# State-to-output (C) products of the leading token groups on the fp32 path, with the fp16 state split and its semaphore counts shifted to match

A Trainium2 kernel in raw Bass, reviewed for correctness before it was run.

## The reference

~~~python
import numpy as np
import jax
import jax.numpy as jnp
def _softmax(x, axis=-1):
    return jax.nn.softmax(x, axis=axis)
def _gelu(x):
    return jax.nn.gelu(x, approximate=True)
def _silu(x):
    return jax.nn.silu(x)
def _sigmoid(x):
    return jax.nn.sigmoid(x)
def _layernorm(x, axis=-1, eps=1e-05):
    m = jnp.mean(x, axis=axis, keepdims=True)
    v = jnp.var(x, axis=axis, keepdims=True)
    return (x - m) / jnp.sqrt(v + eps)
def _scatter_add(tgt, idx, src, axis=0):
    return tgt.at[idx].add(src)
def _segment_sum(src, seg, n):
    return jax.ops.segment_sum(src, seg, n)
kernel_name = 'mk_seq_postln_d1_jaxref_r4_f06ab0'
def setup_inputs(seed: int=0):
    np.random.seed(seed)
    _w = jnp.asarray
    def _L0_attn_setup():
        import jax, jax.numpy as jnp
        import numpy as np
        D_MODEL = 256
        D_STATE = 128
        BATCH = 16
        SEQ = 512
        LN_EPS = 1e-05
        key = jax.random.key(seed)
        ks = jax.random.split(key, 4)
        x = jax.random.normal(ks[0], (BATCH, SEQ, D_MODEL), dtype=jnp.float32)
        A = jax.random.normal(ks[1], (D_STATE, D_STATE), dtype=jnp.float32) * 0.01
        B = jax.random.normal(ks[2], (D_STATE, D_MODEL), dtype=jnp.float32) * 0.01
        C = jax.random.normal(ks[3], (D_MODEL, D_STATE), dtype=jnp.float32) * 0.01
        D = jnp.ones((D_MODEL,), dtype=jnp.float32)
        gamma = jnp.ones((D_MODEL,), dtype=jnp.float32)
        beta = jnp.zeros((D_MODEL,), dtype=jnp.float32)
        return {'x': x, 'A': A, 'B': B, 'C': C, 'D': D, 'gamma': gamma, 'beta': beta}
    _L0_attn_in = _L0_attn_setup()
    def _L0_ffn_setup():
        import jax, jax.numpy as jnp
        import numpy as np
        B, S, H = (2, 1024, 256)
        I = 128
        E = 8
        TOPK = 2
        NGROUP = 2
        TOPK_GROUP = 1
        ROUTED_SCALE = 1.0
        def _silu(x):
            return x * jax.nn.sigmoid(x)
        key = jax.random.key(seed)
        ks = jax.random.split(key, 9)
        def w(k, shape, s=0.05):
            return jax.random.normal(k, shape, dtype=jnp.float32) * s
        return {'hidden_states': jax.random.normal(ks[0], (B, S, H), dtype=jnp.float32), 'router_weight': w(ks[1], (E, H)), 'correction_bias': w(ks[2], (E,)), 'w_gate': w(ks[3], (E, H, I)), 'w_up': w(ks[4], (E, H, I)), 'w_down': w(ks[5], (E, I, H)), 'sw_gate': w(ks[6], (H, I)), 'sw_up': w(ks[7], (H, I)), 'sw_down': w(ks[8], (I, H))}
    _L0_ffn_in = _L0_ffn_setup()
    _d = {'L0_attn_x': _L0_attn_in['x'], 'L0_attn_A': _L0_attn_in['A'], 'L0_attn_B': _L0_attn_in['B'], 'L0_attn_C': _L0_attn_in['C'], 'L0_attn_D': _L0_attn_in['D'], 'L0_attn_gamma': _L0_attn_in['gamma'], 'L0_attn_beta': _L0_attn_in['beta'], 'L0_ffn_router_weight': _L0_ffn_in['router_weight'], 'L0_ffn_correction_bias': _L0_ffn_in['correction_bias'], 'L0_ffn_w_gate': _L0_ffn_in['w_gate'], 'L0_ffn_w_up': _L0_ffn_in['w_up'], 'L0_ffn_w_down': _L0_ffn_in['w_down'], 'L0_ffn_sw_gate': _L0_ffn_in['sw_gate'], 'L0_ffn_sw_up': _L0_ffn_in['sw_up'], 'L0_ffn_sw_down': _L0_ffn_in['sw_down']}
    _x0 = _d['L0_attn_x']
    _d['L0_attn_x'] = jax.random.normal(jax.random.fold_in(jax.random.key(seed), 1), (2, 2048, 256), dtype=_x0.dtype)
    del _x0
    return _d
def reference(L0_attn_x, L0_attn_A, L0_attn_B, L0_attn_C, L0_attn_D, L0_attn_gamma, L0_attn_beta, L0_ffn_router_weight, L0_ffn_correction_bias, L0_ffn_w_gate, L0_ffn_w_up, L0_ffn_w_down, L0_ffn_sw_gate, L0_ffn_sw_up, L0_ffn_sw_down):
    def _L0_attn_ref(x, A, B, C, D, gamma, beta):
        import jax, jax.numpy as jnp
        import numpy as np
        D_MODEL = 256
        D_STATE = 128
        BATCH = 16
        SEQ = 512
        LN_EPS = 1e-05
        bsz, seq, dm = x.shape
        xB = jnp.einsum('bsd,nd->bsn', x, B)
        def step(state, xb_t):
            state = jnp.tanh(state @ A.T + xb_t)
            return (state, state)
        init = jnp.zeros((bsz, A.shape[0]), dtype=x.dtype)
        _, states = jax.lax.scan(step, init, jnp.swapaxes(xB, 0, 1))
        states = jnp.swapaxes(states, 0, 1)
        out = jnp.einsum('bsn,dn->bsd', states, C) + D * x
        y = out + x
        mu = jnp.mean(y, axis=-1, keepdims=True)
        var = jnp.mean(jnp.square(y - mu), axis=-1, keepdims=True)
        return (y - mu) * jax.lax.rsqrt(var + LN_EPS) * gamma + beta
    def _L0_ffn_ref(hidden_states, router_weight, correction_bias, w_gate, w_up, w_down, sw_gate, sw_up, sw_down):
        import jax, jax.numpy as jnp
        import numpy as np
        B, S, H = (2, 1024, 256)
        I = 128
        E = 8
        TOPK = 2
        NGROUP = 2
        TOPK_GROUP = 1
        ROUTED_SCALE = 1.0
        def _silu(x):
            return x * jax.nn.sigmoid(x)
        b, s, h = hidden_states.shape
        x = hidden_states.reshape(-1, h)
        logits = x @ router_weight.T
        scores = jax.nn.sigmoid(logits)
        scores_for_choice = scores + correction_bias[None, :]
        e_per_g = E // NGROUP
        group_scores = jax.lax.top_k(scores_for_choice.reshape(-1, NGROUP, e_per_g), 2)[0].sum(-1)
        group_idx = jax.lax.top_k(group_scores, TOPK_GROUP)[1]
        group_mask = jax.nn.one_hot(group_idx, NGROUP, dtype=scores.dtype).sum(1)
        score_mask = jnp.repeat(group_mask, e_per_g, axis=1)
        masked = jnp.where(score_mask > 0, scores_for_choice, 0.0)
        topk_idx = jax.lax.top_k(masked, TOPK)[1]
        topk_w = jnp.take_along_axis(scores, topk_idx, axis=1)
        topk_w = topk_w / (topk_w.sum(-1, keepdims=True) + 1e-20)
        topk_w = topk_w * ROUTED_SCALE
        comb = (jax.nn.one_hot(topk_idx, E, dtype=x.dtype) * topk_w[..., None]).sum(1)
        g = jnp.einsum('th,ehi->tei', x, w_gate)
        u = jnp.einsum('th,ehi->tei', x, w_up)
        y = jnp.einsum('tei,eih->teh', _silu(g) * u, w_down)
        routed = jnp.einsum('teh,te->th', y, comb).reshape(b, s, h)
        shared = _silu(hidden_states @ sw_gate) * (hidden_states @ sw_up) @ sw_down
        return routed + shared
    x = L0_attn_x
    x = _layernorm(x + _L0_attn_ref(x, L0_attn_A, L0_attn_B, L0_attn_C, L0_attn_D, L0_attn_gamma, L0_attn_beta), axis=-1)
    x = _layernorm(x + _L0_ffn_ref(x, L0_ffn_router_weight, L0_ffn_correction_bias, L0_ffn_w_gate, L0_ffn_w_up, L0_ffn_w_down, L0_ffn_sw_gate, L0_ffn_sw_up, L0_ffn_sw_down), axis=-1)
    return x
_drawn_inputs = setup_inputs
def setup_inputs(seed=0):
    import zlib
    import numpy as np
    out = dict(_drawn_inputs(seed))
    spreads = {'L0_attn_D': (1.0, 0.2), 'L0_attn_gamma': (1.0, 0.2), 'L0_attn_beta': (0.0, 0.1)}
    factors = {'L0_attn_A': 8.0, 'L0_attn_B': 6.224, 'L0_attn_C': 5.965}
    for name, (base, spread) in spreads.items():
        noise = np.random.default_rng([zlib.crc32(name.encode()), seed]).standard_normal(out[name].shape)
        drawn = base * np.exp(spread * noise) if base else spread * noise
        out[name] = jnp.asarray(drawn.astype(out[name].dtype))
    for name, factor in factors.items():
        out[name] = (out[name] * factor).astype(out[name].dtype)
    return out
~~~

## The kernel before

This version passed the check below.

Parts that the change does not touch are left out, as marked.

~~~python
from contextlib import ExitStack
import concourse.bass as bass
from concourse import mybir
ALU = mybir.AluOpType
ACT = mybir.ActivationFunctionType
F32 = mybir.dt.float32
F16 = mybir.dt.float16
I32 = mybir.dt.int32
AX_X = mybir.AxisListType.X
RMAX = bass.bass_isa.ReduceOp.max
P = 128
LN_EPS = 1e-5
MET = 2.0 ** -20
def ssm_moe_kernel(nc, x, A, B, C, D, gamma, beta, router_weight, correction_bias,
                   w_gate, w_up, w_down, sw_gate, sw_up, sw_down, comb_dram, out):
    NB, S, DM = x.shape
    NS = A.shape[0]
    E, _, I = w_gate.shape
    KT = DM // P
    L = NB * S // P
    NCH = P // NB
    WARM = 4
    T4 = 4
    G = L // T4
    GT = T4 * P
    E1 = E + 1
    EPG = E // 2
    assert NS == P and I == P and DM == 2 * P and L % (2 * T4) == 0
    XS = 2.0 ** 11
    WTOP = 14
    with ExitStack() as ctx:
        def sb(name, shape, dt=F32):
            return ctx.enter_context(nc.sbuf_tensor(name, shape, dt))
        def sem(name):
            return ctx.enter_context(nc.semaphore(name))
# ... lines 36 to 51 left out
        AT = sb("AT", [P, NS])
        BT = sb("BT", [P, KT, NS])
        CT = sb("CT", [P, KT, P])
# ... lines 55 to 101 left out
        bank = [ctx.enter_context(nc.psum_tensor(f"bank{i}", [P, 512], F32)) for i in range(8)]
# ... lines 103 to 116 left out
        skip_done, res_done = sem("skip_done"), sem("res_done")
        wmax_part, wmax_known, wstep, weights_ready = sem("wmax_part"), sem("wmax_known"), sem("wstep"), sem("weights_ready")
        w_high = [sem(f"w_high{i}") for i in range(5)]
        def ahead_sems(prefix):
            names = ("c_done y1_done st1_done mv1_done scaled1 z1_done st2_done mv2_done x2_ready "
                     "rstd1_ready rstd2_ready x2_turned x2_high x2_low logits_done th_done choice_step route_step").split()
            return {name: sem(prefix + name) for name in names}
        main, again = ahead_sems(""), ahead_sems("again_")
        again_up, again_rstd_step = sem("again_up"), sem("again_rstd_step")
        states_high, states_low, rstd_step, rstd3_ready = sem("states_high"), sem("states_low"), sem("rstd_step"), sem("rstd3_ready")
        comb_turned, combT_ready, comb_written = sem("comb_turned"), sem("combT_ready"), sem("comb_written")
        comb_in = [sem(f"comb_in{e}") for e in range(E)]
        up_done, silu_done, gu_done, h_done, h_high, h_low, down_done = (
            sem("up_done"), sem("silu_done"), sem("gu_done"), sem("h_done"),
            sem("h_high"), sem("h_low"), sem("down_done"))
        last_down = sem("last_down")
        z2_done, st3_done, mv3_done, out_ready, out_sent = (
            sem("z2_done"), sem("st3_done"), sem("mv3_done"), sem("out_ready"), sem("out_sent"))
        x_dram = x.rearrange("b s d -> (b s) d").rearrange("(p l) d -> p l d", l=L)
        out_dram = out.rearrange("b s d -> (b s) d").rearrange("(p l) d -> p l d", l=L)
        chunks = [L // T4 - 1] + list(range(L // T4 - 1))
        pairs = [c * T4 // 2 + j for c in chunks for j in range(T4 // 2)]
        WEIGHT_LOADS = [
            (w_gate.rearrange("e (k p) i -> p (e k) i", p=P), wg[:, 1:E1, :, :].rearrange("p e k i -> p (e k) i"),
             sw_gate.rearrange("(k p) i -> p k i", p=P), wg[:, 0, :, :]),
            (w_up.rearrange("e (k p) i -> p (e k) i", p=P), wu[:, 1:E1, :, :].rearrange("p e k i -> p (e k) i"),
             sw_up.rearrange("(k p) i -> p k i", p=P), wu[:, 0, :, :]),
            (w_down.rearrange("e i d -> i e d"), wd[:, 1:E1, :], sw_down, wd[:, 0, :])]
        NVEC = 3
        FIRST = 2
        HALVES = 2 * (len(pairs) - FIRST)
        PE_AT = {1: (0, 0), 2: (0, 1), 4: (1, 0), 5: (1, 1), 16: (4, 0), 17: (4, 1), 20: (5, 0), 21: (5, 1),
                 24: (6, 0), 25: (6, 1)}
        ACT_AT = {18: 5, 22: 6, 26: 7}
        UP_FROM = 26
        NUP = 2 * 3 * KT
        CHOICE_STEPS, STEPS = 10, 6
        block = ctx.enter_context(nc.Block())
        @block.sync
        def _(sp):
            def load_x(n):
                parts = [(0, 2, x_in[chunks[n]]), (2, 4, x_rest)] if n == 0 else [(0, 4, x_in[chunks[n]])]
                for t0, t1, arrived in parts:
                    part = slice(chunks[n] * T4 + t0, chunks[n] * T4 + t1)
                    sp.dma_start(xres[:, part, :], x_dram[:, part, :]).then_inc(arrived, 16)
            def load_weights(i):
                routed, to_routed, shared, to_shared = WEIGHT_LOADS[i]
                sp.dma_start(to_routed, routed).then_inc(w_in[i], 16)
                sp.dma_start(to_shared, shared).then_inc(w_in[i], 16)
            sp.dma_start(A_sb[:, :], A).then_inc(AB_in, 16)
            sp.dma_start(B_sb[:, :], B).then_inc(AB_in, 16)
            load_x(0)
            load_x(1)
            sp.dma_start(C_sb[:, :, :], C.rearrange("(k p) n -> p k n", p=P)).then_inc(Cr_in, 16)
            sp.dma_start(rw_sb[:, :], router_weight).then_inc(Cr_in, 16)
            sp.dma_start(D_bc[:, :], D.partition_broadcast(P)).then_inc(D_in, 16)
            load_x(2)
            load_weights(0)
            load_x(3)
            load_x(4)
            load_weights(1)
            load_x(5)
            load_weights(2)
            load_x(6)
            sp.dma_start(gamma_bc[:, :], gamma.partition_broadcast(P)).then_inc(vecs_in, 16)
            sp.dma_start(beta_bc[:, :], beta.partition_broadcast(P)).then_inc(vecs_in, 16)
            sp.dma_start(cbias_bc[:, :], correction_bias.partition_broadcast(P)).then_inc(vecs_in, 16)
# ... lines 184 to 187 left out
            def spread_comb(g):
# ... lines 189 to 192 left out
                for e in range(E):
                    if not isinstance(g, int):
                        sp.wait_ge(h_done, (g - 1) * E + (e + 1))
                    sp.dma_start(comb_all[:, e, :], comb_dram[e, bass.ds(g * GT, GT)].partition_broadcast(P)
# ... lines 197 to 205 left out
        def _(pe):
# ... lines 207 to 227 left out
            def drive(s, tile):
                if s % 2 == 0 and s < 2 * FIRST:
                    pe.wait_ge(xT_first, s + 2)
                elif s % 2 == 0 and s < L:
                    pe.wait_ge(xT_done, s - 2 * FIRST + 2)
                for k in range(KT):
                    pe.matmul(ps_scan[s % 2][:, 0:P], BT[:, k, :], xT[:, k, tile, :], start=(k == 0), stop=False)
            def scan_step(s, tiles, before):
                if s:
                    pe.wait_ge(scan_tanh, s)
                pe.matmul(ps_scan[s % 2][:, 0:P], AT[:, :], before, start=False, stop=True).then_inc(scan_mm, 1)
                if s + 1 < len(tiles):
                    drive(s + 1, tiles[s + 1])
            for n in range(FIRST):
                for k in range(KT):
                    turn_x(n, k)
            pe.wait_ge(AB_done, 1)
            pe.wait_ge(seed_clear, 2)
            seeds = seed[:, :, :].rearrange("p b c -> p (b c)")
            tiles = list(range(L - WARM, L)) + 2 * list(range(L))
            drive(0, tiles[0])
            for s in range(WARM + L):
                scan_step(s, tiles, seeds if s in (0, WARM) else run_state[:, (s - 1) % 2, :])
                if s < HALVES:
                    turn_x(FIRST + s // 2, s % 2)
                if s == WARM:
                    turn_Cr()
            def piece(e, g, par, sems, halves=(0, 1)):
                for half in halves:
                    if e in (0, 1):
                        if half == 0 and e == 1:
                            pe.wait_ge(sems["y1_done"], g * 2 + 1)
                        elif half == 0 and (not isinstance(g, int) or g):
                            pe.wait_ge(sems["th_done"], g)
                        elif half == 0:
                            pe.wait_ge(Cr_done, 2)
                        dst = ps_misc[:, half * DM:(half + 1) * DM]
                        t = 2 * e + half
                        if isinstance(g, int) and g == 0:
                            last = pe.matmul(dst, states[:, t, :], CT[:, :, :].rearrange("p k d -> p (k d)"),
                                             start=True, stop=True)
                        else:
                            pe.wait_ge(states_low, g)
                            for m, (ps, pc) in enumerate(((0, 0), (0, 1), (1, 0))):
                                last = pe.matmul(dst, states16[:, ps, t, :], C16[:, pc, :, :].rearrange("p k d -> p (k d)"),
                                                 start=(m == 0), stop=(m == 2))
                        last.then_inc(sems["c_done"], 1)
                    elif e in (4, 5):
                        if half == 0 and e == 4:
                            pe.wait_ge(sems["x2_ready"], g * T4 + 2)
                        elif half == 0:
                            pe.wait_ge(sems["x2_low"], g * 2 + 1)
                        for j in range(2):
                            pe.transpose(ps_misc[:, (half * 2 + j) * P:(half * 2 + j + 1) * P],
                                         x2[:, par, 2 * (e - 4) + j, half * P:(half + 1) * P],
                                         ident[:, :]).then_inc(sems["x2_turned"], 1)
                    elif e == 6:
                        if half == 0:
                            pe.wait_ge(sems["x2_low"], g * 2 + 2)
                        for t in (2 * half, 2 * half + 1):
                            n = 0
                            for px, pw in ((0, 0), (0, 1), (1, 0)):
                                for k in range(KT):
                                    last = pe.matmul(ps_misc[:, t * E:(t + 1) * E], x2T[:, par, px, k, t * P:(t + 1) * P],
                                                     rw16[:, pw, k, :], start=(n == 0), stop=(n == 3 * KT - 1))
                                    n += 1
                            last.then_inc(sems["logits_done"], 1)
            def up_products(e, par, b, of=range(NUP)):
                for n in of:
                    ps, w = ((ps_g[b], wg16), (ps_u[b], wu16))[n // (NUP // 2)]
                    m = n % (NUP // 2)
                    pw, px = ((0, 0), (0, 1), (1, 0))[m % 3]
                    last = pe.matmul(ps[:, :], w[:, pw, e, m // 3, :], x2T[:, par, px, m // 3, :],
                                     start=(m == 0), stop=(m == NUP // 2 - 1))
                return last
            def up(g, e, par, b):
                n = g * E1 + e
                if not isinstance(n, int) or n >= 2:
                    pe.wait_ge(gu_done, n - 1)
                if e == 0:
                    pe.wait_ge(main["x2_low"], g * 2 + 2)
                up_products(e, par, b).then_inc(up_done, 1)
            def early_up(n):
                last = up_products(n // NUP, 0, n // NUP, of=(n % NUP,))
                if n % NUP == NUP - 1:
                    last.then_inc(up_done, 1)
            n_up = 0
            for i in range(L):
                s = WARM + L + i
                scan_step(s, tiles, seeds if i == 0 else states[:, i - 1, :])
                if i in PE_AT:
                    e, half = PE_AT[i]
                    piece(e, 0, 0, main, halves=(half,))
                if i == UP_FROM:
                    pe.wait_ge(weights_ready, 4)
                if i >= UP_FROM:
                    for n in (n_up, n_up + 1):
                        early_up(n)
                    n_up += 2
            for n in range(n_up, 2 * NUP):
                early_up(n)
            pe.wait_ge(met_known, 1)
            runs_met = pe.value_load(met[0:1, 0:1], min_val=0, max_val=1)
            with pe.If(runs_met == 0):
                with pe.Fori(0, NCH) as c:
                    with pe.Fori(0, L // 2) as l:
                        for j in range(2):
                            for k in range(KT):
                                pe.matmul(ps_scan[j][:, 0:NB], BT[:, k, :],
                                                 xT[:, k, l * 2 + j, :].rearrange("p (b c) -> p c b", b=NB)[:, c, :],
                                                 start=(k == 0), stop=False)
                            pe.wait_ge(fb_tanh, c * L + l * 2 + (j + 1))
                            pe.matmul(ps_scan[j][:, 0:NB], AT[:, :], fb_state[:, 1 - j, :],
                                      start=False, stop=True).then_inc(fb_mm, 1)
                pe.wait_ge(fb_kept, NCH * L)
                for e in range(E1):
                    piece(e, 0, 0, again)
                for e in range(2):
                    up_products(e, 0, e).then_inc(again_up, 1)
                pe.wait_ge(again["route_step"], STEPS)
            def turn_comb(g):
                pe.wait_ge(main["route_step"], (g + 1) * STEPS)
                if not isinstance(g, int) or g:
                    pe.wait_ge(combT_ready, g)
                for t in range(T4):
                    last = pe.transpose(ps_comb[0:E, t * P:(t + 1) * P], comb[:, t, :], ident[:, :])
                last.then_inc(comb_turned, 1)
            def down_product(e, t, m, start=False):
                ph, pw = ((0, 0), (0, 1), (1, 0))[m]
                return pe.matmul(ps_y[t // 2][:, (t % 2) * DM:(t % 2 + 1) * DM],
                                 h16[:, e % 3, ph, t * P:(t + 1) * P], wd16[:, pw, e, :],
                                 start=start, stop=(e == E1 - 1 and m == 2), skip_group_check=True)
            def down(g, e):
                pe.wait_ge(h_low, g * E1 + (e + 1))
                if e == 0 and (not isinstance(g, int) or g):
                    pe.wait_ge(z2_done, 2 * g)
                for t in range(T4):
                    for m in range(3):
                        last = down_product(e, t, m, start=(e == 0 and t % 2 == 0 and m == 0))
                last.then_inc(down_done, 1)
            def group(g, par, first=False, final=False):
                for e in range(E1):
                    b = (par + e) % 2
                    if e < E1 - 1:
                        if e or not first:
                            up(g, e + 1, par, 1 - b)
                    elif not final:
                        up(g + 1, 0, 1 - par, 1 - b)
                        turn_comb(g + 1)
                    if e:
                        down(g, e - 1)
                    elif not first:
                        down(g - 1, E1 - 1)
                    if not final:
                        piece(e, g + 1, 1 - par, main)
            turn_comb(0)
            pe.wait_ge(weights_ready, 5)
            group(0, 0, first=True)
            group(1, 1)
            with pe.Fori(1, G // 2 - 1) as two:
                group(two * 2, 0)
                group(two * 2 + 1, 1)
            group(G - 2, 0)
            group(G - 1, 1, final=True)
            pe.wait_ge(h_high, G * E1)
            for t in range(T4):
                for m in range(2):
                    down_product(E1 - 1, t, m)
            pe.wait_ge(h_low, G * E1)
            for t in range(T4):
                down_product(E1 - 1, t, 2).then_inc(last_down, 1)
        @block.scalar
        def _(act):
            def piece(e, g, par, sems):
                if e in (5, 6):
                    half = e - 5
                    act.wait_ge(sems["x2_turned"], g * 8 + 4 * (half + 1))
                    nc.scalar.activation(
                        x2T[:, par, 0, :, half * 2 * P:(half + 1) * 2 * P],
                        ps_misc[:, :].rearrange("p (k t) -> p k t", k=KT), ACT.Copy, scale=XS).then_inc(sems["x2_high"], 1)
                elif e == 7:
                    act.wait_ge(sems["logits_done"], (g + 1) * T4)
                    if not isinstance(g, int) or g:
                        act.wait_ge(sems["choice_step"], g * CHOICE_STEPS)
                    nc.scalar.activation(th[:, :, :], ps_misc[:, 0:T4 * E].rearrange("p (t e) -> p t e", t=T4),
                                         ACT.Tanh, scale=l_un[:, 0:1]).then_inc(sems["th_done"], 1)
            act.wait_ge(seed_clear, 1)
            nc.scalar.activation(act_warm[:, :], seed[:, 0, 0:1], ACT.Silu)
# ... lines 416 to 443 left out
                            nc.scalar.activation(states[:, l * 2 + j, :].rearrange("p (b c) -> p c b", b=NB)[:, c, :],
                                                 ps_scan[j][:, 0:NB], ACT.Tanh).then_inc(fb_kept, 1)
                            nc.scalar.activation(fb_state[:, j, :], ps_scan[j][:, 0:NB], ACT.Tanh).then_inc(fb_tanh, 1)
                for e in range(E1):
                    piece(e, 0, 0, again)
                act.wait_ge(again_up, 2)
            def silu(g, e, b):
                n = g * E1 + e
                act.wait_ge(up_done, n + 1)
                if not isinstance(n, int) or n >= 2:
                    act.wait_ge(gu_done, n - 1)
                nc.scalar.activation(sg[:, b, :], ps_g[b][:, :], ACT.Silu, scale=g_un[:, 0:1]).then_inc(silu_done, 1)
            def high(g, e, b):
                n = g * E1 + e
                if e:
                    act.wait_ge(h_done, g * E + e)
                else:
                    act.wait_ge(gu_done, n + 1)
                if not isinstance(n, int) or n >= 3:
                    act.wait_ge(down_done, n - 2)
                nc.scalar.activation(h16[:, e % 3, 0, :], h[:, b, :], ACT.Copy).then_inc(h_high, 1)
            def copy_comb(g):
                act.wait_ge(comb_turned, g + 1)
                if not isinstance(g, int) or g:
                    act.wait_ge(comb_written, g * 16)
                nc.scalar.activation(combT[:, :], ps_comb[0:E, 0:GT], ACT.Copy).then_inc(combT_ready, 1)
            def group(g, par, first=False, final=False):
                for e in range(E1):
                    silu(g, e, (par + e) % 2)
                    if e == 0 and first:
                        copy_comb(0)
                    if e == 0 and not final:
                        act.wait_ge(main["c_done"], (g + 1) * T4)
                        nc.scalar.activation(states16[:, 0, :, :], states[:, bass.ds((g + 1) * T4, T4), :],
                                             ACT.Copy, scale=XS).then_inc(states_high, 1)
                    if e == 7 and not final:
                        piece(e, g + 1, 1 - par, main)
                    elif e == 8 and not final:
                        copy_comb(g + 1)
                    high(g, e, (par + e) % 2)
                    if e < 7 and not final:
                        piece(e, g + 1, 1 - par, main)
            group(0, 0, first=True)
            group(1, 1)
            with act.Fori(1, G // 2 - 1) as two:
                group(two * 2, 0)
                group(two * 2 + 1, 1)
            group(G - 2, 0)
            group(G - 1, 1, final=True)
        @block.vector
        def _(dve):
            nc.vector.memset(seed[:, :, :], 0.0).then_inc(seed_clear, 1)
            nc.vector.memset(fb_state[:, :, :], 0.0).then_inc(seed_clear, 1)
            dve.wait_ge(AB_turned, 1)
            nc.vector.tensor_copy(AT[:, :], ps_mats[0][:, 0:P])
            nc.vector.tensor_copy(BT[:, :, :].rearrange("p k n -> p (k n)"), ps_mats[0][:, P:(KT + 1) * P]).then_inc(AB_done, 1)
            UN = 2.0 ** -WTOP / XS
            HS = 2.0 ** 15 / (DM * DM * 4)
            WEIGHTS = [
                (0, wg[:, :, :, :].rearrange("p e k i -> p (e k i)"), wg16[:, :, :, :, :].rearrange("p a e k i -> p a (e k i)")),
                (1, wu[:, :, :, :].rearrange("p e k i -> p (e k i)"), wu16[:, :, :, :, :].rearrange("p a e k i -> p a (e k i)")),
                (2, rwT[:, :, :].rearrange("p k e -> p (k e)"), rw16[:, :, :, :].rearrange("p a k e -> p a (k e)")),
                (3, wd[:, :, :].rearrange("p e d -> p (e d)"), wd16[:, :, :, :].rearrange("p a e d -> p a (e d)")),
# ... lines 507 to 527 left out
            def split(i):
# ... lines 529 to 531 left out
                nc.vector.scalar_tensor_tensor(parts[:, 1, :], flat, wscale[:, i:i + 1], parts[:, 0, :],
                                               ALU.mult, ALU.subtract).then_inc(weights_ready, 1)
            for n in range(FIRST):
                for k in range(KT):
                    dve.wait_ge(xT_turned, 2 * n + k + 1)
                    nc.vector.tensor_copy(xT[:, k, pairs[n] * 2:pairs[n] * 2 + 2, :].rearrange("p j c -> p (j c)"),
                                          ps_xT[2 * n + k][:, 0:2 * P]).then_inc(xT_first, 1)
            dve.wait_ge(Cr_turned, 1)
            nc.vector.tensor_copy(rwT[:, :, :].rearrange("p k n -> p (k n)"),
                                  ps_mats[1][:, KT * P:KT * P + KT * E]).then_inc(Cr_done, 1)
            nc.vector.tensor_copy(CT[:, :, :].rearrange("p k n -> p (k n)"),
                                  ps_mats[1][:, 0:KT * P]).then_inc(Cr_done, 1)
            dve.wait_ge(Cr_done, 2)
            greatest(2)
            greatest(4)
            for i in (0, 1, 3):
                dve.wait_ge(w_in[min(i, 2)], 16 * 2)
                greatest(i)
            scales()
            for i in (0, 1, 3, 2):
                split(i)
            def stats(k, g, src, st_sem, mv_sem, t0, t1):
                for t in range(t0, t1):
                    nc.vector.bn_stats(st[:, k, t, :], src(t)).then_inc(st_sem, 1)
                dve.wait_ge(st_sem, g * T4 + t1)
                nc.vector.memset(carrier[:, :], 0.0)
                for t in range(t0, t1):
                    nc.vector.bn_aggr(mv[:, k, t, :], st[:, k, t, :]).then_inc(mv_sem, 1)
            def piece(e, g, par, sems):
                if e in (1, 2):
                    e -= 1
                    dve.wait_ge(sems["c_done"], g * T4 + 2 * (e + 1))
                    dst, sums = y1[:, 2 * e:2 * e + 2, :], ps_misc[:, :].rearrange("p (j d) -> p j d", j=2)
                    skip = xskip[:, bass.ds(g * T4 + 2 * e, 2), :]
                    if isinstance(g, int) and g == 0:
                        nc.vector.tensor_tensor(dst, sums, skip, ALU.add).then_inc(sems["y1_done"], 1)
                    else:
                        nc.vector.scalar_tensor_tensor(dst, sums, c_un[:, 0:1], skip, ALU.mult, ALU.add
                                                       ).then_inc(sems["y1_done"], 1)
                    dve.wait_ge(sems["y1_done"], g * 2 + (e + 1))
                    stats(0, g, lambda t: y1[:, t, :], sems["st1_done"], sems["mv1_done"], 2 * e, 2 * e + 2)
                    dve.wait_ge(sems["mv1_done"], g * T4 + 2 * (e + 1))
                    for t in (2 * e, 2 * e + 1):
                        nc.vector.scalar_tensor_tensor(y1[:, t, :], y1[:, t, :], mv[:, 0, t, 0:1], gamma_bc[:, :],
                                                       ALU.subtract, ALU.mult).then_inc(sems["scaled1"], 1)
                elif e == 3:
                    dve.wait_ge(sems["rstd1_ready"], g + 1)
                    for t in range(T4):
                        dve.wait_ge(sems["scaled1"], g * T4 + (t + 1))
                        nc.vector.scalar_tensor_tensor(y1[:, t, :], y1[:, t, :], rstd[:, 0, 1, t:t + 1],
                                                       xres[:, g * T4 + t, :], ALU.mult, ALU.add).then_inc(sems["z1_done"], 1)
                    dve.wait_ge(sems["z1_done"], (g + 1) * T4)
                    stats(1, g, lambda t: y1[:, t, :], sems["st2_done"], sems["mv2_done"], 0, T4)
                elif e == 4:
                    dve.wait_ge(sems["rstd2_ready"], g + 1)
                    dve.wait_ge(sems["mv2_done"], (g + 1) * T4)
                    for t in range(T4):
                        nc.vector.tensor_scalar(x2[:, par, t, :], y1[:, t, :], mv[:, 1, t, 0:1],
                                                rstd[:, 1, 1, t:t + 1], ALU.subtract, ALU.mult).then_inc(sems["x2_ready"], 1)
                elif e in (5, 6):
                    half = e - 5
                    dve.wait_ge(sems["x2_high"], g * 2 + half + 1)
                    nc.vector.scalar_tensor_tensor(
                        x2T[:, par, 1, :, half * 2 * P:(half + 1) * 2 * P],
                        ps_misc[:, :].rearrange("p (k t) -> p k t", k=KT), XS,
                        x2T[:, par, 0, :, half * 2 * P:(half + 1) * 2 * P], ALU.mult, ALU.subtract).then_inc(sems["x2_low"], 1)
# ... lines 598 to 627 left out
            def weigh(g, sems):
# ... lines 629 to 639 left out
                then(nc.vector.reciprocal(total[:, :, 0], total[:, :, 1]))
                if not isinstance(g, int) or g:
                    dve.wait_ge(comb_turned, g)
                then(tt(comb[:, :, :], kept[:, :, :], total[:, :, 0:1].to_broadcast([P, T4, E]), ALU.mult))
                assert done == STEPS, done
            dve.wait_ge(res_done, 2)
            dve.wait_ge(weights_ready, 4)
            for e in range(E1):
                piece(e, 0, 0, main)
# ... lines 649 to 668 left out
            def inner(g, e, b):
                n = g * E1 + e
                dve.wait_ge(silu_done, n + 1)
                if not isinstance(n, int) or n >= 2:
                    dve.wait_ge(h_low, n - 1)
                if e == 0:
                    nc.vector.scalar_tensor_tensor(h[:, b, :], ps_u[b][:, :], u_un[:, 0:1], sg[:, b, :],
                                                   ALU.mult, ALU.mult).then_inc(gu_done, 1)
                else:
                    nc.vector.scalar_tensor_tensor(gu[:, b, :], ps_u[b][:, :], u_un[:, 0:1], sg[:, b, :],
                                                   ALU.mult, ALU.mult).then_inc(gu_done, 1)
                    dve.wait_ge(gu_done, n + 1)
                    dve.wait_ge(comb_in[e - 1], (g + 1) * 16)
                    nc.vector.tensor_tensor(h[:, b, :], comb_all[:, e - 1, :], gu[:, b, :], ALU.mult).then_inc(h_done, 1)
            def close(step, g, par):
                if step == 0:
                    dve.wait_ge(down_done, (g + 1) * E1)
                    for j in range(2):
                        part = x2[:, par, 2 * j:2 * j + 2, :]
                        nc.vector.scalar_tensor_tensor(z2[:, 2 * j:2 * j + 2, :], ps_y[j][:, :].rearrange("p (j d) -> p j d", j=2), y_un[:, 0:1],
                                                       part, ALU.mult, ALU.add).then_inc(z2_done, 1)
                elif step == 1:
                    dve.wait_ge(z2_done, (g + 1) * 2)
                    stats(2, g, lambda t: z2[:, t, :], st3_done, mv3_done, 0, T4)
                else:
                    dve.wait_ge(rstd3_ready, g + 1)
                    dve.wait_ge(mv3_done, (g + 1) * T4)
                    for t in range(T4):
                        nc.vector.tensor_scalar(xskip[:, g * T4 + t, :], z2[:, t, :], mv[:, 2, t, 0:1],
                                                rstd[:, 2, 1, t:t + 1], ALU.subtract, ALU.mult).then_inc(out_ready, 1)
            def group(g, par, first=False, final=False):
                for e in range(E1):
                    if e == 1 and first:
                        piece(1, 1, 1, main)
                    inner(g, e, (par + e) % 2)
                    if e == 0 and not final:
                        dve.wait_ge(states_high, g + 1)
                        nc.vector.scalar_tensor_tensor(states16[:, 1, :, :], states[:, bass.ds((g + 1) * T4, T4), :], XS,
                                                       states16[:, 0, :, :], ALU.mult, ALU.subtract).then_inc(states_low, 1)
                    if e in (1, 5, 6) and not first:
                        close((1, 5, 6).index(e), g - 1, 1 - par)
                    if not final:
                        if e > 1 or not first:
                            piece(e, g + 1, 1 - par, main)
                        if e == 7:
                            choose(g + 1, main)
                            weigh(g + 1, main)
            dve.wait_ge(res_done, L // T4)
            group(0, 0, first=True)
            group(1, 1)
            with dve.Fori(1, G // 2 - 1) as two:
                group(two * 2, 0)
                group(two * 2 + 1, 1)
            group(G - 2, 0)
            group(G - 1, 1, final=True)
            g = G - 1
            for half in range(2):
                dve.wait_ge(last_down, 2 * (half + 1))
                part = x2[:, g % 2, 2 * half:2 * half + 2, :]
                nc.vector.scalar_tensor_tensor(z2[:, 2 * half:2 * half + 2, :], ps_y[half][:, :].rearrange("p (j d) -> p j d", j=2), y_un[:, 0:1],
                                               part, ALU.mult, ALU.add).then_inc(z2_done, 1)
                dve.wait_ge(z2_done, g * 2 + half + 1)
                stats(2, g, lambda t: z2[:, t, :], st3_done, mv3_done, 2 * half, 2 * half + 2)
            for half in range(2):
                dve.wait_ge(rstd3_ready, g + half + 1)
                for t in (2 * half, 2 * half + 1):
                    nc.vector.tensor_scalar(xskip[:, g * T4 + t, :], z2[:, t, :], mv[:, 2, t, 0:1],
                                            rstd[:, 2, 1, t:t + 1], ALU.subtract, ALU.mult).then_inc(out_ready, 1)
        @block.gpsimd
        def _(pool):
# ... lines 739 to 789 left out
            def low(g, e, b):
                pool.wait_ge(h_high, g * E1 + (e + 1))
                nc.gpsimd.tensor_tensor(h16[:, e % 3, 1, :], h[:, b, :], h16[:, e % 3, 0, :], ALU.subtract).then_inc(h_low, 1)
            def group(g, par, first=False, final=False):
                count = g * 3 + (2 if first else 1)
                for e in range(E1):
                    low(g, e, (par + e) % 2)
                    if e == 2 and not final:
                        rsqrt(0, g + 1, main["mv1_done"], rstd_step, main["rstd1_ready"], count)
                    elif e == 3 and not final:
                        rsqrt(1, g + 1, main["mv2_done"], rstd_step, main["rstd2_ready"], count + 1)
                    elif e == 5 and not first:
                        rsqrt(2, g - 1, mv3_done, rstd_step, rstd3_ready, count + (0 if final else 2))
            group(0, 0, first=True)
            group(1, 1)
            with pool.Fori(1, G // 2 - 1) as two:
                group(two * 2, 0)
                group(two * 2 + 1, 1)
            group(G - 2, 0)
            group(G - 1, 1, final=True)
            for half in range(2):
                rsqrt(2, G - 1, mv3_done, rstd_step, rstd3_ready, (G - 1) * 3 + 2 + half, 2 * half, 2 * half + 2)
_INS = ["L0_attn_x", "L0_attn_A", "L0_attn_B", "L0_attn_C", "L0_attn_D", "L0_attn_gamma", "L0_attn_beta",
        "L0_ffn_router_weight", "L0_ffn_correction_bias", "L0_ffn_w_gate", "L0_ffn_w_up", "L0_ffn_w_down",
        "L0_ffn_sw_gate", "L0_ffn_sw_up", "L0_ffn_sw_down"]
def kernel(**inputs):
# ... lines 816 to 820 left out
    for name in _INS:
        a = np.ascontiguousarray(inputs[name])
        arrays[f"in_{name}_dram"] = a
        args.append(nc.dram_tensor(f"in_{name}_dram", a.shape, mybir.dt.from_np(a.dtype), kind="ExternalInput").ap())
    shape = inputs["L0_attn_x"].shape
    args.append(nc.dram_tensor("comb_dram", (*inputs["L0_ffn_router_weight"].shape[:1], shape[0] * shape[1]), F32,
                               kind="Internal").ap())
    args.append(nc.dram_tensor("out_0_dram", shape, F32, kind="ExternalOutput").ap())
# ... lines 829 to 832 left out
~~~

## The change

Group 0 already multiplies its states by C in one fp32 product, while later groups use three fp16 products on a scaled high/low split. The change introduces `WHOLE = 2` so that groups 0 and 1 both take the fp32 product, and the first pass through `group` no longer has to split states on the Scalar and Vector engines. The split begins in `group(1)` for group 2, and the waits on `states_high` and `states_low` are renumbered. The wait for the last split weight joins the one already made at `UP_FROM`.

~~~diff
--- before.py
+++ after.py
@@ -148,8 +148,9 @@
         PE_AT = {1: (0, 0), 2: (0, 1), 4: (1, 0), 5: (1, 1), 16: (4, 0), 17: (4, 1), 20: (5, 0), 21: (5, 1),
                  24: (6, 0), 25: (6, 1)}
         ACT_AT = {18: 5, 22: 6, 26: 7}
         UP_FROM = 26
+        WHOLE = 2
         NUP = 2 * 3 * KT
         CHOICE_STEPS, STEPS = 10, 6
         block = ctx.enter_context(nc.Block())
         @block.sync
@@ -262,13 +263,13 @@
                         elif half == 0:
                             pe.wait_ge(Cr_done, 2)
                         dst = ps_misc[:, half * DM:(half + 1) * DM]
                         t = 2 * e + half
-                        if isinstance(g, int) and g == 0:
+                        if isinstance(g, int) and g < WHOLE:
                             last = pe.matmul(dst, states[:, t, :], CT[:, :, :].rearrange("p k d -> p (k d)"),
                                              start=True, stop=True)
                         else:
-                            pe.wait_ge(states_low, g)
+                            pe.wait_ge(states_low, g - WHOLE + 1)
                             for m, (ps, pc) in enumerate(((0, 0), (0, 1), (1, 0))):
                                 last = pe.matmul(dst, states16[:, ps, t, :], C16[:, pc, :, :].rearrange("p k d -> p (k d)"),
                                                  start=(m == 0), stop=(m == 2))
                         last.then_inc(sems["c_done"], 1)
@@ -318,9 +319,9 @@
                 if i in PE_AT:
                     e, half = PE_AT[i]
                     piece(e, 0, 0, main, halves=(half,))
                 if i == UP_FROM:
-                    pe.wait_ge(weights_ready, 4)
+                    pe.wait_ge(weights_ready, 5)
                 if i >= UP_FROM:
                     for n in (n_up, n_up + 1):
                         early_up(n)
                     n_up += 2
@@ -380,9 +381,8 @@
                         down(g - 1, E1 - 1)
                     if not final:
                         piece(e, g + 1, 1 - par, main)
             turn_comb(0)
-            pe.wait_ge(weights_ready, 5)
             group(0, 0, first=True)
             group(1, 1)
             with pe.Fori(1, G // 2 - 1) as two:
                 group(two * 2, 0)
@@ -471,9 +471,9 @@
                 for e in range(E1):
                     silu(g, e, (par + e) % 2)
                     if e == 0 and first:
                         copy_comb(0)
-                    if e == 0 and not final:
+                    if e == 0 and not first and not final:
                         act.wait_ge(main["c_done"], (g + 1) * T4)
                         nc.scalar.activation(states16[:, 0, :, :], states[:, bass.ds((g + 1) * T4, T4), :],
                                              ACT.Copy, scale=XS).then_inc(states_high, 1)
                     if e == 7 and not final:
@@ -562,9 +562,9 @@
                     e -= 1
                     dve.wait_ge(sems["c_done"], g * T4 + 2 * (e + 1))
                     dst, sums = y1[:, 2 * e:2 * e + 2, :], ps_misc[:, :].rearrange("p (j d) -> p j d", j=2)
                     skip = xskip[:, bass.ds(g * T4 + 2 * e, 2), :]
-                    if isinstance(g, int) and g == 0:
+                    if isinstance(g, int) and g < WHOLE:
                         nc.vector.tensor_tensor(dst, sums, skip, ALU.add).then_inc(sems["y1_done"], 1)
                     else:
                         nc.vector.scalar_tensor_tensor(dst, sums, c_un[:, 0:1], skip, ALU.mult, ALU.add
                                                        ).then_inc(sems["y1_done"], 1)
@@ -700,10 +700,10 @@
                 for e in range(E1):
                     if e == 1 and first:
                         piece(1, 1, 1, main)
                     inner(g, e, (par + e) % 2)
-                    if e == 0 and not final:
-                        dve.wait_ge(states_high, g + 1)
+                    if e == 0 and not first and not final:
+                        dve.wait_ge(states_high, g + 2 - WHOLE)
                         nc.vector.scalar_tensor_tensor(states16[:, 1, :, :], states[:, bass.ds((g + 1) * T4, T4), :], XS,
                                                        states16[:, 0, :, :], ALU.mult, ALU.subtract).then_inc(states_low, 1)
                     if e in (1, 5, 6) and not first:
                         close((1, 5, 6).index(e), g - 1, 1 - par)
~~~

## The check

The check is the build for the chip, then a run in the instruction-level simulator with its race detector on. The run must end, and the outputs must be finite and agree with the reference within bounds. The ways it can end:

A. it passes
B. a data race: two accesses to the same memory (SBUF, PSUM or DRAM) that nothing orders, a PSUM bank conflict among them
C. a semaphore race: a wait that different increments can meet, or an increment or clear that is not ordered with a wait and can change what the wait sees
D. deadlock or hang: instructions wait on each other for ever, whether the build finds the cycle, the simulator stops, or the run times out
E. NaN or inf turns up in an output or on the way
F. wrong values: finite, but they differ from the reference by more than the check allows
G. a read of memory that was never written or still holds another tile's data, or an access out of bounds
H. the build refuses the kernel: no space, an operand or instruction that the hardware rules do not allow, or a check of the builder such as low-precision accumulation
I. the chip stops the program with an error

## The review, before the run

Sizes: L = 2·2048/128 = 32, T4 = 4, G = 8. `Fori(1, 3)` covers groups 2 to 5, and groups 0, 1, 6 and 7 are Python ints.

**Split counts.** Scalar and Vector now skip the split when `first`, so group g ≥ 1 makes the split for g+1 and `states_high` stands at g afterwards.
- Vector waits `g + 2 - WHOLE` = g. In group 1 that is 1, which is right.
- PE in `piece(e, g+1)` waits `g - WHOLE + 1`, which is g for that piece. Group 2 waits for 1 and group 7 for 6, both right.
- The symbolic forms only add and subtract constants, as `n - 1` already does.

**Reuse of `states16`.** Scalar still waits `c_done >= (g+1)*T4`. In group 1 that is 8, and groups 0 and 1 give four increments each. Later groups read the old split before those increments, and Vector follows through `states_high`. This is safe.

**Scaling.** The fp32 product carries no XS or weight scale. Vector's branch for g < WHOLE uses plain `ALU.add` without `c_un`. PE and Vector therefore agree for group 1.

**`ps_misc`.** Piece 0 of group 1 waits `th_done >= 1` and piece 1 waits `y1_done >= 3`. Neither changed, and `start=True, stop=True` per half is as before.

**`weights_ready` at `UP_FROM`.** The visible Vector loop makes four splits, `(0, 1, 3, 2)`. The fifth, for C, must lie in hidden code, most likely after the group-0 pieces.
- PE stops at i = 26 only after issuing that step's scan matmul and the logits (i = 24, 25). Scalar can therefore still run tanh 26 and piece 7, and Vector can run the pieces, the choice and the routing.
- A deadlock arises only if the C split stands behind something that needs the end of the scan, such as the convergence test. The visible code does not settle this.
- If the wait is met, it also orders every later C16 read in group 1 and after.

**The fp32 operand, which deserves the least trust.** The branch now admits g = 1, but its body is unchanged:
`t = 2 * e + half`
`last = pe.matmul(dst, states[:, t, :], CT[...]`
`states` is indexed by the token position in the whole chunk. The scan reads `states[:, i - 1, :]` for i up to 31, and the split reads `states[:, bass.ds((g + 1) * T4, T4), :]`. `states16` holds a single group, so the local t is correct only there.

For g = 1 the four products read states 0, 1, 2, 3 where 4, 5, 6, 7 are needed. The index lacks `g * T4`. For g = 0 the two agree, which is why the earlier version passed.

Vector then adds these sums to `xskip[:, bass.ds(g * T4 + 2 * e, 2), :]`, which is the right skip for tokens 4 to 7. Each of the 128 chunks thus gets four tokens with another token's state contribution: 512 of 4096 rows.

**Size of the error.** C has spread about 0.06 over 128 states of magnitude around 0.6, so C·state is about 0.4 per element. Substituting an unrelated token's term gives an error near 0.5 against y = out + x of spread about 2. After the two normalisations this leaves errors of order 0.1 in the FFN input, and changed expert choices can enlarge them. This is far above rounding, and everything stays finite.

**Races and uninitialised reads.** States 0 to 3 were written before `scan_tanh` counts that the PE has already waited for in the scan, and are only read here, so the race detector has nothing to report. The fallback waits `fb_kept` before any reread. No tile is read unwritten. Operand shapes are unchanged and the fp32 product is the one group 0 already uses, so the build has no reason to object.

Chances: A 4%, B 2%, C 1%, D 11%, E 1%, F 79%, G 1%, H 1%, I 0%.
Forecast: F

## The result

The version gave wrong values.

~~~text
output 0 (2, 2048, 256): relative error 6.225e-02 (under 2e-2 is asked for); farthest at (1, 1190, 139): -3.0109550952911377 for -1.9219623804092407
~~~

## The repair

A later version passed the same check. Against the failing version:

~~~diff
--- before.py
+++ after.py
@@ -259,19 +259,19 @@
                         if half == 0 and e == 1:
                             pe.wait_ge(sems["y1_done"], g * 2 + 1)
                         elif half == 0 and (not isinstance(g, int) or g):
                             pe.wait_ge(sems["th_done"], g)
                         elif half == 0:
                             pe.wait_ge(Cr_done, 2)
                         dst = ps_misc[:, half * DM:(half + 1) * DM]
                         t = 2 * e + half
                         if isinstance(g, int) and g < WHOLE:
-                            last = pe.matmul(dst, states[:, t, :], CT[:, :, :].rearrange("p k d -> p (k d)"),
+                            last = pe.matmul(dst, states[:, g * T4 + t, :], CT[:, :, :].rearrange("p k d -> p (k d)"),
                                              start=True, stop=True)
                         else:
                             pe.wait_ge(states_low, g - WHOLE + 1)
                             for m, (ps, pc) in enumerate(((0, 0), (0, 1), (1, 0))):
                                 last = pe.matmul(dst, states16[:, ps, t, :], C16[:, pc, :, :].rearrange("p k d -> p (k d)"),
                                                  start=(m == 0), stop=(m == 2))
                         last.then_inc(sems["c_done"], 1)
                     elif e in (4, 5):
                         if half == 0 and e == 4:
~~~

## Why

**The fault.** The change lets group 1 into a branch written for group 0. On the PE, `if isinstance(g, int) and g == 0:` became `if isinstance(g, int) and g < WHOLE:` with `WHOLE = 2`, and the body kept its index:

`t = 2 * e + half`
`last = pe.matmul(dst, states[:, t, :], CT[:, :, :].rearrange("p k d -> p (k d)"),`

`piece` reaches this branch with e in (0, 1) and half in (0, 1), so t runs over 0, 1, 2, 3. That is a position inside a group. `states` is indexed by the position in the whole chunk of L = 32 tokens. The scan reads `states[:, i - 1, :]` for i up to L - 1, and the split reads `states[:, bass.ds((g + 1) * T4, T4), :]`.

For g = 0 the two positions coincide. For g = 1 the products need states 4 to 7, but the PE reads 0 to 3. The old path for group 1 read `states16[:, ps, t, :]`, which holds one group, so there the local t was correct.

**From there to the message.** `group(0, 0, first=True)` on the PE calls `piece(e, g + 1, 1 - par, main)`, that is, with g = 1. The wrong sums land in `ps_misc`. Vector adds them to `xskip[:, bass.ds(g * T4 + 2 * e, 2), :]`, the skip rows for positions 4 to 7. Those four positions in each of the 128 chunks carry another token's state term through the norms and the FFN.

The reported place agrees with this. Row (1, 1190) is flat row 2048 + 1190 = 3238. Under `rearrange("(p l) d -> p l d", l=L)`, 3238 = 101 · 32 + 6, so it is chunk 101, position 6. Position 6 is group 1, t = 2, and it was given the state of position 2. About an eighth of the rows are wrong, each by a moderate amount, which fits a relative error of 6.225e-02 with no NaN.

**The repair.** It changes one operand, to `states[:, g * T4 + t, :]`. For g = 0 the value is unchanged, so the first group and the `again` pass, which calls `piece` with g = 0, are as before. For g = 1 it reads 4 to 7. This cures the fault: the operand is now the one the reference needs, and no bound or check was moved.

**Lines with no part in it.** The repair leaves these alone, and the later version passed with them:
- the renumbered waits `states_low, g - WHOLE + 1` and `states_high, g + 2 - WHOLE`;
- the `not first` guards on the split;
- Vector's `g < WHOLE` branch without `c_un`;
- the wait `weights_ready, 5` moved to `UP_FROM`.

The last one did not hang in either run.

**Not settled.** The tool names a single element, the farthest, so the set of wrong rows is derived from the code. How much of the error comes directly from the state term, and how much from changed expert choices, was not measured.

## On a chip

Yes, it would do harm: the matmul is legal and well ordered and simply reads another slice of `states`, so a chip would compute the same wrong rows and raise no error. This rests on the code; no chip run is shown.

## The review in hindsight

The review named the fault and its letter. The deciding step was to read the body of the widened branch with the new value of g rather than stopping at the condition: "The branch now admits g = 1, but its body is unchanged". It then compared the index with the other users of `states`, found that "The index lacks `g * T4`", and explained why g = 0 had hidden it. The repair adds exactly that term, and the reported element falls in position 6, inside the range 4 to 7 it predicted.

Its main other suspicion, that the wait for the fifth split weight might hang the PE in mid-scan, was left at 11% because the split for C is among the lines left out. The run ended, so that wait was met.

## What to carry to other kernels

When a special case for the first trip is widened to more trips, substitute the new trip number into every index of its body: a term multiplied by the trip number may be missing because it used to be zero. Take particular care when a path switches from a buffer that holds one group to one that holds them all, since in the second a local index is right for group 0 alone. Dividing the reported worst element by the layout (here 3238 = 101 · 32 + 6) shows quickly which group that element belongs to.
